# A change to a kernel

A Trainium2 kernel in raw Bass. Each change is traced through the code before it is run; then its result is given, and at the end why.

## The inputs

From the reference program:

~~~python
kernel_name = 'mk_cond_resid_d1_seqx_r2_bb4d94'
~~~

The reference program's inputs, by name, type and shape:

~~~text
x: float32 [64, 128, 512]
fside_16xSxS_0: float32 [16, 128, 128]
cond_64: float32 [64, 64]
mask_BxS_bk0: bool [64, 128]
L0_cond_g_in: float32 [512]
L0_cond_null_attn_bias: float32 [16]
L0_cond_Wq: float32 [512, 1024]
L0_cond_Wkv: float32 [512, 128]
L0_cond_Wo: float32 [1024, 512]
L0_cond_g_out: float32 [512]
~~~

## The kernel

This version passes the check below. Parts that the changes do not touch are left out, as marked.

~~~python
from contextlib import ExitStack
import concourse.bass as bass
from concourse import mybir
F32 = mybir.dt.float32
F32R = mybir.dt.float32r
U8 = mybir.dt.uint8
ALU = mybir.AluOpType
ACT = mybir.ActivationFunctionType
P = 128
B, N, DIM = 64, 128, 512
H, DH = 16, 64
INNER = H * DH
EPS = 1e-5
# ... lines 14 to 19 stand in the diff
GB = 2
TOK = GB * N
GROUPS = B // GB
HC = 4
CB = H // HC
CG = GB * CB
# ... lines 26 to 32 stand in the diff
    2: [("kv", 0, 1)],
    3: [("q", 0, 1)],
    4: [("q", 1, 1), ("v", 0, 1)],
    5: [("q", 2, 1)],
# ... lines 37 to 47 stand in the diff
    x_pairs = x.rearrange("(q r) p d -> q p r d", r=2 * GB)
    out_pairs = out.rearrange("(q r) p d -> q p r d", r=2 * GB)
    mask_pairs = mask.rearrange("(q r) n -> q (r n)", r=2 * GB)
    with ExitStack() as ctx:
        def sb(name, shape, dt=F32):
            return ctx.enter_context(nc.sbuf_tensor(name, shape, dt))
        def psum(name, shape):
# ... lines 55 to 81 stand in the diff
        v_raw = sb("v_raw", [P, TOK])
        keys = sb("keys", [P, 2, GB, 2, N], F32R)
# ... lines 84 to 90 stand in the diff
        w_sum = sb("w_sum", [P, 2, HC])
        w_inv = sb("w_inv", [P, 2, HC])
        w_nrm = sb("w_nrm", [P, 2, HC, N])
        wt_hi, wt_lo = sb("wt_hi", [P, 2, HC, N], F32R), sb("wt_lo", [P, 2, HC, N], F32R)
# ... lines 95 to 112 stand in the diff
        x_copied = [sem(f"x_copied{i}") for i in range(2)]
        stored = [sem(f"stored{i}") for i in range(2)]
# ... lines 115 to 125 stand in the diff
        xt_hi_made = sem("xt_hi_made")
        k_raw_made, v_raw_made = sem("k_raw_made"), sem("v_raw_made")
        k_hi_made, k_lo_made = sem("k_hi_made"), sem("k_lo_made")
        v_hi_made = sem("v_hi_made")
        q_hi_made = sem("q_hi_made")
        s_done, s_low_made, s_read = sem("s_done"), sem("s_low_made"), sem("s_read")
        bias_b_made = sem("bias_b_made")
        exp_made, inv_made, nrm_made = sem("exp_made"), sem("inv_made"), sem("nrm_made")
        wt_done, wt_hi_made, wt_lo_made = sem("wt_done"), sem("wt_hi_made"), sem("wt_lo_made")
        pv_done, o_hi_made, o_lo_made = sem("pv_done"), sem("o_hi_made"), sem("o_lo_made")
        o_done = sem("o_done")
# ... lines 137 to 143 stand in the diff
            eng.wait_ge(s, value)
        def apart(eng):
            eng.sem_inc(waits_taken, 1)
        def run_pairs(eng, body):
            body(0, True, False)
            with eng.Fori(1, PAIRS - 1) as p:
                body(p, False, False)
            body(PAIRS - 1, False, True)
        def steps(last):
            return range(CP + (TAIL if last else 0))
        def live(t, lag, first, last):
            return not (first and t < lag) and t - lag < CP
        def out_batch(p, t, step, first, last):
            back = t // CB - 2
            if t % CB != step or (first and back < 0) or (last and back >= 2 * GB):
                return None
            return 2 * GB * p + back, (t - 2 * CB) % CP
        def front_parts(p, t, first, last):
# ... lines 162 to 168 stand in the diff
        @block.sync
        def _(sp):
            def copy_x(q, k):
                sp.wait_ge(ld_x[k], 16 * (q + 1))
                apart(sp)
                sp.dma_start(x_res[:, k], x_in[:, k]).then_inc(x_copied[k], 16)
            def reload_x(q, k):
                sp.wait_ge(x_copied[k], 16 * q)
                apart(sp)
                sp.wait_ge(xn_made, GB * (2 * q + k - 1))
                apart(sp)
                sp.wait_ge(mask_made, 2 * q + k - 1)
                apart(sp)
                load_x(q, k)
            def load_x(q, k):
# ... lines 184 to 207 stand in the diff
                reload_x(1, k)
            def body(p, copies, loads):
                for k in range(2):
                    for b in range(GB):
                        sp.wait_ge(y_out_made, GB * (2 * p + k) + b + 1)
                        apart(sp)
                        sp.dma_start(out_pairs[p, :, GB * k + b, :], y_out[:, b]).then_inc(stored[b], 16)
                    if copies:
                        copy_x(p + 1, k)
                    if loads:
                        reload_x(p + 2, k)
            with sp.Fori(0, PAIRS - 2) as p:
                body(p, True, True)
            body(PAIRS - 2, True, False)
            body(PAIRS - 1, False, False)
            for b in range(GB):
                sp.wait_ge(stored[b], 16 * GROUPS)
        @block.tensor
        def _(pe):
# ... lines 227 to 240 stand in the diff
                s = t % 2
                wait(pe, nrm_made, n + 1)
                wait(pe, wt_lo_made, n)
                for i in range(HC):
                    mm = pe.transpose(ps_wt[:, i], w_nrm[:, s, i], ident[:])
                mm.then_inc(wt_done, 1)
            def values(n, g, t):
                b, s, slot = t // CB % GB, t % 2, t // CG % 2
# ... lines 249 to 255 stand in the diff
                    mm = pe.matmul(ps_pv[:], v[:, slot, b, odd if par else even], w[:, s, par::2],
                                   start=(j == 0), stop=(j == len(todo) - 1))
                mm.then_inc(pv_done, 1)
            def project_out(n, batch, t):
                b, c, s = t // CB % GB, t % CB, t % 2
                wait(pe, o_lo_made, n + 1)
                if c == 0:
                    wait(pe, y_nrm_made, batch - 1)
                todo = [(o, w, i) for i in range(2) for o, w in ((o_hi, wo_hi), (o_hi, wo_lo), (o_lo, wo_hi))]
                for j, (o, w, i) in enumerate(todo):
                    mm = pe.matmul(ps_o[b][:], o[:, s, i], w[:, 2 * c + i],
                                   start=(c == 0 and j == 0), stop=(c == CB - 1 and j == len(todo) - 1))
                mm.then_inc(o_done, 1)
            def project(ps, f, w_hi, w_lo, cols):
                todo = [(k, w, xt) for k in range(KT) for w, xt in ((w_hi, xt_hi), (w_lo, xt_hi), (w_hi, xt_lo))]
                for j, (k, w, xt) in enumerate(todo):
                    mm = pe.matmul(ps[:, 0:TOK], w[:, k, cols], xt[:, k], start=(j == 0), stop=(j == len(todo) - 1))
                return mm
# ... lines 274 to 280 stand in the diff
                    for j in range(KX * GB):
# ... lines 282 to 288 stand in the diff
                    apart(pe)
                    for b in range(GB):
                        mm = pe.transpose(ps[:, DH * b:DH * (b + 1)], v_raw[DH:P, N * b:N * (b + 1)], ident[DH:P, DH:P])
                else:
# ... lines 293 to 303 stand in the diff
                for t in steps(last):
                    n = CP * p + t
# ... lines 306 to 312 stand in the diff
                        scores(n + 1, 2 * p + (t + 1) // CG, (t + 1) % CP)
                    if live(t, LAG_PV, first, last):
                        values(n - LAG_PV, 2 * p + (t - LAG_PV) // CG, (t - LAG_PV) % CP)
                    for f, slot, kind, i in front_parts(p, t, first, last):
                        front(f, kind, i)
            run_pairs(pe, body)
        @block.vector
        def _(dve):
# ... lines 321 to 339 stand in the diff
                s = t % 2
                wait(dve, exp_made, n + 1)
                wait(dve, nrm_made, n - 1)
                nc.vector.reciprocal(w_inv[:, s], w_sum[:, s]).then_inc(inv_made, 1)
            def weights_lo(n, t):
                s = t % 2
                wait(dve, wt_hi_made, n + 1)
                wait(dve, pv_done, n - 1)
                nc.vector.tensor_tensor(wt_lo[:, s], ps_wt[:], wt_hi[:, s].bitcast(F32),
                                        ALU.subtract).then_inc(wt_lo_made, 1)
            def heads_lo(n, t):
# ... lines 351 to 353 left out
                nc.vector.scalar_tensor_tensor(out=o_lo[:, s], in0=ps_pv[:], scalar=nv_col[:, 0:1],
                                               in1=o_hi[:, s].bitcast(F32), op0=ALU.add,
                                               op1=ALU.subtract).then_inc(o_lo_made, 1)
# ... lines 357 to 359 left out
                wait(dve, y_mv_made, batch)
                nc.vector.bn_stats(y_stats[:, b], ps_o[b][:]).then_inc(y_stat_made, 1)
                wait(dve, y_stat_made, batch + 1)
                wait(dve, y_shift_made, batch - 1)
                apart(dve)
                nc.vector.bn_aggr(y_mv[:, b], y_stats[:, b]).then_inc(y_mv_made, 1)
            def x_stats_of(f, k):
                wait(dve, ld_x[k], 8 * (f - k) + 16)
# ... lines 368 to 386 stand in the diff
                                        ALU.add).then_inc(mask_made, 1)
            def front(f, slot, kind, i):
                use = USE[kind, i]
                ps = ps_proj[use % 2]
                if kind == "x":
                    wait(dve, xt_hi_made, KT * f + KX * (i + 1))
                    for j in range(KX):
                        k = KX * i + j
                        ins = nc.vector.scalar_tensor_tensor(
# ... lines 396 to 413 stand in the diff
                                            ps[:, 0:GB * DH].rearrange("p (b d) -> p b d", b=GB),
                                            v_hi[:, slot, :, DH:2 * DH].bitcast(F32), ALU.subtract
                                            ).then_inc(proj_read, 1)
                else:
                    for half in range(2):
                        up, across = slice(DH * half, DH * (half + 1)), slice(DH * (1 - half), DH * (2 - half))
                        wait(dve, q_hi_made, 2 * QT * f + 2 * i + half + 1)
                        ins = nc.vector.tensor_tensor(q_sb[across, slot, 2 * i + half], ps[up, 0:TOK],
                                                      q_sb[up, slot, 2 * i + half].bitcast(F32), ALU.subtract)
                    ins.then_inc(proj_read, 1)
            def keys_lo(f, slot):
                wait(dve, k_hi_made, 2 * f + 2)
                for half in range(2):
                    ins = nc.vector.tensor_tensor(
                        keys[DH * half:DH * (half + 1), slot, :, 1], k_raw[:].rearrange("p (b n) -> p b n", b=GB),
                        keys[0:DH, slot, :, 0].bitcast(F32), ALU.subtract)
                ins.then_inc(k_lo_made, 1)
            for z in (v_hi, v_lo):
                nc.vector.memset(z[:, :, :, 0:DH].bitcast(F32), 0.0)
# ... lines 433 to 466 stand in the diff
                    if t < CP:
                        logits(n, 2 * p + t // CG, t)
                    if live(t, LAG_SUM, first, last):
                        inverse(n - LAG_SUM, t - LAG_SUM)
# ... lines 471 to 477 stand in the diff
                        keys_lo(2 * p + t // CG + 1, (t // CG + 1) % 2)
                    if done := out_batch(p, t, STEP_OUT_STATS, first, last):
                        out_stats(*done)
                    if not last:
# ... lines 482 to 488 stand in the diff
            def weights_hi(n, t):
                s = t % 2
                wait(act, wt_done, n + 1)
                wait(act, pv_done, n - 1)
                nc.scalar.copy(wt_hi[:, s], ps_wt[:]).then_inc(wt_hi_made, 1)
            def exponentials(n, t):
                s = t % 2
                wait(act, nrm_made, n - 1)
                wait(act, inv_made, n - 1)
                for j in range(HC):
                    if j % 2 == 0:
                        wait(act, s_read, 2 * n + j // 2 + 1)
                    ins = nc.scalar.activation(w_exp[:, s, j], logit[:, s, j], ACT.Exp, bias=neg_max[:, s, j:j + 1],
                                               scale=-1.0, accum_out=w_sum[:, s, j:j + 1])
                ins.then_inc(exp_made, 1)
            def heads_hi(n, t):
                s = t % 2
                wait(act, pv_done, n + 1)
                wait(act, o_done, n - 1)
                nc.scalar.activation(o_hi[:, s], ps_pv[:], ACT.Identity, bias=nv_col[:, 0:1]).then_inc(o_hi_made, 1)
            def out_norm(batch, t):
                b = t // CB % GB
                wait(act, y_shift_made, batch + 1)
# ... lines 512 to 517 stand in the diff
                if kind == "x":
                    wait(act, proj_done, USES * f + use + 1)
                    for j in range(KX):
                        k = KX * i + j
# ... lines 522 to 527 stand in the diff
                                       k_raw[:].rearrange("p (b n) -> p b n", b=GB)).then_inc(k_hi_made, 1)
                elif kind == "v":
                    wait(act, proj_done, USES * f + use + 1)
                    nc.scalar.copy(v_hi[:, slot, :, DH:2 * DH],
                                   ps[:, 0:GB * DH].rearrange("p (b d) -> p b d", b=GB)).then_inc(v_hi_made, 1)
                else:
                    wait(act, proj_done, USES * f + use + 1)
                    for half in range(2):
# ... lines 536 to 553 stand in the diff
                    if live(t, LAG_HEADS, first, last):
                        heads_hi(n - LAG_HEADS, t - LAG_HEADS)
                    for f, slot, kind, i in front_parts(p, t - 1, first, last):
                        front(f, slot, kind, i)
                    if live(t, LAG_T, first, last):
                        weights_hi(n - LAG_T, t - LAG_T)
                    if done := out_batch(p, t, STEP_OUT_NORM, first, last):
# ... lines 561 to 566 stand in the diff
            def masked_bias(n, g, t):
# ... lines 568 to 574 stand in the diff
            def normalize(n, t):
                s = t % 2
                wait(pool, inv_made, n + 1)
                wait(pool, wt_done, n - 1)
                nc.gpsimd.tensor_tensor(w_nrm[:, s], w_exp[:, s, :, 0:N],
                                        w_inv[:, s].unsqueeze(2).to_broadcast([P, HC, N]),
                                        ALU.mult).then_inc(nrm_made, 1)
            def x_rstd_of(f):
                wait(pool, x_mv_made, GB * (f + 1))
                wait(pool, x_rstd_made, f)
                nc.gpsimd.tensor_tensor(x_var[:], x_mv[:, :, 1], eps_col[:], ALU.add).then_inc(x_var_made, 1)
# ... lines 586 to 591 stand in the diff
                wait(pool, y_mv_made, batch + 1)
                wait(pool, y_nrm_made, batch - 1)
                nc.gpsimd.tensor_tensor(y_var[:, c], y_mv[:, b, 1:2], eps_col[:, 0:1], ALU.add).then_inc(y_var_made, 1)
                wait(pool, y_var_made, batch + 1)
                nc.gpsimd.tensor_tensor(y_rstd[:, c], y_var[:, c], pow_col[:, 0:1], ALU.pow).then_inc(y_rstd_made, 1)
                wait(pool, y_rstd_made, batch + 1)
                apart(pool)
                nc.gpsimd.tensor_scalar(y_shift[:, c], y_mv[:, b, 0:1], -1.0, y_rstd[:, c], ALU.mult,
                                        ALU.mult).then_inc(y_shift_made, 1)
            def residual(batch, p, t):
                slot, b = t // CG % 2, t // CB % GB
                wait(pool, y_nrm_made, batch + 1)
                nc.gpsimd.tensor_tensor(y_nrm[:, b], y_nrm[:, b], gout_row[:], ALU.mult).then_inc(y_g_made, 1)
                wait(pool, y_g_made, batch + 1)
                if b == 0:
                    wait(pool, x_copied[slot], 16 * (p + 1))
                wait(pool, stored[b], stored_before(batch, b))
                nc.gpsimd.tensor_tensor(y_out[:, b], y_nrm[:, b], x_res[:, slot, b], ALU.add).then_inc(y_out_made, 1)
            def stored_before(batch, b):
                return 8 * (batch - b)
            nc.gpsimd.memset(ident[:], 0.0).then_inc(ident_zero, 1)
            pool.wait_ge(ident_zero, 1)
            nc.gpsimd.affine_select(out=ident[:], in_=ident[:], compare_op=ALU.not_equal, fill=1.0, base=0,
# ... lines 615 to 626 stand in the diff
                    if live(t, LAG_SUM, first, last):
                        normalize(n - LAG_SUM, t - LAG_SUM)
                    if t < CP and not (last and t == CP - 1):
                        masked_bias(n + 1, 2 * p + (t + 1) // CG, (t + 1) % CP)
                    if not last and t % CG == STEP_STATS:
                        x_rstd_of(2 * p + t // CG + 2)
                    if done := out_batch(p, t, STEP_OUT_STATS, first, last):
                        y_scale(*done)
                    if done := out_batch(p, t, STEP_OUT_ADD, first, last):
# ... lines 636 to 639 left out
def kernel(**inputs):
# ... lines 641 to 646 left out
    for name in _INS:
        a = _np.ascontiguousarray(inputs[name])
        arrays[f"in_{name}_dram"] = a
        args.append(nc.dram_tensor(f"in_{name}_dram", a.shape, _mybir.dt.from_np(a.dtype), kind="ExternalInput").ap())
    out = nc.dram_tensor("out_dram", (B, N, DIM), F32, kind="ExternalOutput").ap()
# ... lines 652 to 654 left out
~~~

## The check

Each version is built for the chip and then run in the instruction-level simulator with its race detector on. The run must end, and the outputs must be finite and agree with the reference within bounds. A version can fail by a data race, a semaphore race, a deadlock, NaN or inf, wrong values, a read of memory that it has not written, or a refusal by the build. The simulator fills memory that was never written with NaN and refuses most reads of bytes that still belong to an earlier tile. The race detector takes semaphore waits and drains, with what follows from them, as order. Queue order serves between TensorE's matmuls and transposes, except in the row-tile case below; on another engine it does not order a compute instruction's write after an earlier compute instruction's read, whatever the distance. It also counts as data races, when nothing orders them, two engines on one PSUM bank and 32-partition quadrant, reads included; two matmuls from different row tiles of one tiling mode into one bank and quadrant; and two Pool instructions in which different Q7 cores both read or both write the same 16 partitions, the cores being counted from each operand's start partition. A wait on an engine's compute instruction covers its earlier compute instructions. Most reads of SBUF or PSUM bytes last written under another tensor's name are refused, padding included.

## Change 1, to the kernel above

~~~diff
--- before.py
+++ after.py
@@ -14,6 +14,7 @@
 SCALE = DH ** -0.5
 MASKED = 1e38
 KT = DIM // P
+WP = 4
 KX = 2
 XT = KT // KX
 OT = INNER // P
@@ -26,7 +27,7 @@
 PAIRS = GROUPS // 2
 CP = 2 * CG
 QT = INNER // P
-LAG_SUM, LAG_T, LAG_PV, LAG_HEADS, LAG_O = 1, 2, 3, 4, 4
+LAG_SUM, LAG_T, LAG_PV, LAG_HEADS, LAG_O = 1, 2, 3, 4, 5
 FRONT = {
     0: [("q", 6, 0), ("q", 7, 0)],
     1: [("x", 0, 1), ("x", 1, 1)],
@@ -37,11 +38,14 @@
     6: [("q", 3, 1), ("q", 4, 1)],
     7: [("q", 5, 1)],
 }
-STEP_K_LO = 4
+STEP_K_LO = 5
 USE = {part[:2]: j for j, part in enumerate(sorted((part for parts in FRONT.values() for part in parts),
                                                    key=lambda part: -part[2]))}
 USES = len(USE)
-STEP_STATS, STEP_XN = 4, 6
+READ = {part: j for j, part in enumerate(part for part in USE if part[0] != "kv")}
+READS = len(READ)
+PROLOGUE = [(kind, i) for kind, i in USE if (kind, i, 0) not in FRONT[0]]
+STEP_STATS, STEP_XN = 3, 4
 STEP_OUT_STATS, STEP_OUT_NORM, STEP_OUT_ADD = 0, 1, 2
 TAIL = CB + STEP_OUT_ADD + 1
 def attention_block(nc, x, attn_bias, null_kv, mask, g_in, null_bias, wq, wkv, wo, g_out, out):
@@ -55,27 +59,37 @@
             return ctx.enter_context(nc.psum_tensor(name, shape, F32))
         def sem(name):
             return ctx.enter_context(nc.semaphore(name))
+        small = sb("small", [P, 64])
+        columns = iter(range(64))
+        def cols(width, rows=P):
+            first = [next(columns) for _ in range(width)][0]
+            return small[0:rows, first:first + width]
         ident = sb("ident", [P, P])
         wq_hi, wq_lo = sb("wq_hi", [P, KT, INNER], F32R), sb("wq_lo", [P, KT, INNER], F32R)
         wkv_hi, wkv_lo = sb("wkv_hi", [P, KT, 2 * DH], F32R), sb("wkv_lo", [P, KT, 2 * DH], F32R)
         wo_hi, wo_lo = sb("wo_hi", [P, OT, DIM], F32R), sb("wo_lo", [P, OT, DIM], F32R)
-        w_raw = sb("w_raw", [P, KT * INNER])
+        w_raw = sb("w_raw", [P, WP, KT * INNER // WP])
         bias_c = sb("bias_c", [P, H, N])
         nb_row = sb("nb_row", [P, H])
-        gin_col = sb("gin_col", [P, KT])
+        gin_col = cols(KT)
         gout_row = sb("gout_row", [P, DIM])
-        nk_col = sb("nk_col", [DH, 1])
-        nv_col = sb("nv_col", [P, 1])
-        eps_col = sb("eps_col", [P, 2])
-        pow_col = sb("pow_col", [P, 2])
+        nk_col = cols(1, rows=DH)
+        k_shift = cols(1, rows=DH)
+        nv_col = cols(1)
+        v_shift = cols(1)
+        minus_one = cols(2)
+        eps_col = cols(2)
+        pow_col = cols(2)
         x_in = sb("x_in", [P, 2, GB, DIM])
         x_res = sb("x_res", [P, 2, GB, DIM])
         mask_u8 = sb("mask_u8", [P, 2, GB, N], U8)
         mask_add = sb("mask_add", [P, 2, GB, N])
         x_stats = sb("x_stats", [P, GB, 6])
         x_mv = sb("x_mv", [P, GB, 2])
-        x_var = sb("x_var", [P, GB])
-        x_rstd = sb("x_rstd", [P, GB])
+        x_var = cols(GB)
+        x_rstd = cols(GB)
+        x_mr = cols(GB)
+        x_shift = cols(GB)
         xn = sb("xn", [P, GB, DIM])
         xt_hi, xt_lo = sb("xt_hi", [P, KT, TOK], F32R), sb("xt_lo", [P, KT, TOK], F32R)
         k_raw = sb("k_raw", [DH, TOK])
@@ -84,7 +98,7 @@
         v_hi, v_lo = sb("v_hi", [P, 2, GB, 3 * DH], F32R), sb("v_lo", [P, 2, GB, 3 * DH], F32R)
         q_sb = sb("q_sb", [P, 2, H, TOK], F32R)
         bias_b = sb("bias_b", [P, 2, HC, N])
-        s_low = sb("s_low", [P, 2, 2, N])
+        s_low = sb("s_low", [P, HC, N])
         logit = sb("logit", [P, 2, HC, N + 1])
         neg_max = sb("neg_max", [P, 2, HC])
         w_exp = sb("w_exp", [P, 2, HC, N + 1])
@@ -95,18 +109,19 @@
         o_hi, o_lo = sb("o_hi", [P, 2, 2, N], F32R), sb("o_lo", [P, 2, 2, N], F32R)
         y_stats = sb("y_stats", [P, 2, 6])
         y_mv = sb("y_mv", [P, 2, 2])
-        y_var = sb("y_var", [P, 2])
-        y_rstd = sb("y_rstd", [P, 2])
-        y_shift = sb("y_shift", [P, 2])
+        y_var = cols(2)
+        y_rstd = cols(2)
+        y_shift = cols(2)
         y_nrm = sb("y_nrm", [P, 2, DIM])
         y_out = sb("y_out", [P, 2, DIM])
-        ps_s = [psum(f"ps_s{i}", [P, 2, 2, N]) for i in range(2)]
+        ps_s = psum("ps_s", [P, HC, 2, N])
         ps_wt = psum("ps_wt", [P, HC, N])
         ps_pv = psum("ps_pv", [P, 2, N])
         ps_proj = [psum(f"ps_proj{i}", [P, 512]) for i in range(2)]
         ps_o = [psum(f"ps_o{i}", [P, DIM]) for i in range(2)]
         ld_const = sem("ld_const")
-        ld_wkv, ld_wq, ld_wo = sem("ld_wkv"), sem("ld_wq"), sem("ld_wo")
+        ld_wkv = sem("ld_wkv")
+        ld_wq, ld_wo = [sem(f"ld_wq{i}") for i in range(WP)], [sem(f"ld_wo{i}") for i in range(WP)]
         ld_bias = sem("ld_bias")
         ld_x = [sem(f"ld_x{i}") for i in range(2)]
         ld_mask = [sem(f"ld_mask{i}") for i in range(2)]
@@ -115,11 +130,14 @@
         ident_zero, ident_made = sem("ident_zero"), sem("ident_made")
         filled = sem("filled")
         waits_taken = sem("waits_taken")
-        w_hi_made, w_lo_made = sem("w_hi_made"), sem("w_lo_made")
+        wkv_hi_made, wkv_lo_made = sem("wkv_hi_made"), sem("wkv_lo_made")
+        wq_hi_made, wq_lo_made, wo_hi_made = sem("wq_hi_made"), sem("wq_lo_made"), sem("wo_hi_made")
+        wo_lo_by_dve, wo_lo_by_pool = sem("wo_lo_by_dve"), sem("wo_lo_by_pool")
+        shifts_made = sem("shifts_made")
         bias_shifted, bias_made = sem("bias_shifted"), sem("bias_made")
         mask_made = sem("mask_made")
-        x_stat_made, x_mv_made, x_var_made, x_rstd_made = (sem("x_stat_made"), sem("x_mv_made"),
-                                                           sem("x_var_made"), sem("x_rstd_made"))
+        x_stat_made, x_mv_made, x_var_made = sem("x_stat_made"), sem("x_mv_made"), sem("x_var_made")
+        x_rstd_made, x_mr_made, x_shift_made = sem("x_rstd_made"), sem("x_mr_made"), sem("x_shift_made")
         xn_made = sem("xn_made")
         proj_done = sem("proj_done")
         proj_read = sem("proj_read")
@@ -137,7 +155,14 @@
         y_stat_made, y_mv_made, y_var_made, y_rstd_made, y_shift_made = (
             sem("y_stat_made"), sem("y_mv_made"), sem("y_var_made"), sem("y_rstd_made"), sem("y_shift_made"))
         y_nrm_made, y_g_made, y_out_made = sem("y_nrm_made"), sem("y_g_made"), sem("y_out_made")
-        CONST_LOADS = 8
+        CONST_LOADS = 6
+        wkv_raw = w_nrm[:, 0].rearrange("p h n -> p (h n)")
+        def wq_piece(w, i):
+            return w[:, :, INNER // WP * i:INNER // WP * (i + 1)]
+        def wo_piece(w, i):
+            return w[:, OT // WP * i:OT // WP * (i + 1)]
+        def raw_piece(i, k):
+            return w_raw[:, i].rearrange("p (k n) -> p k n", k=k)
         def wait(eng, s, value):
             if isinstance(value, int) and value <= 0:
                 return
@@ -162,7 +187,7 @@
             if (first and t < 0) or t >= CP:
                 return
             for kind, i, ahead in FRONT[t % CG]:
-                if first and t < CG and ahead == 0 or last and t // CG + ahead == 2:
+                if last and t // CG + ahead == 2:
                     continue
                 yield 2 * p + t // CG + ahead, (t // CG + ahead) % 2, kind, i
         block = ctx.enter_context(nc.Block())
@@ -184,24 +209,24 @@
                 sp.dma_start(x_in[:, k], x_pairs[q, :, GB * k:GB * (k + 1), :]).then_inc(ld_x[k], 16)
                 sp.dma_start(mask_u8[:, k].rearrange("p b n -> p (b n)"),
                              mask_pairs[q, TOK * k:TOK * (k + 1)].partition_broadcast(P)).then_inc(ld_mask[k], 16)
+            load_x(0, 0)
+            sp.dma_start(wkv_raw.rearrange("p (k n) -> p k n", k=KT),
+                         wkv.rearrange("(k p) n -> p k n", p=P)).then_inc(ld_wkv, 16)
             sp.dma_start(gin_col[:], g_in.rearrange("(k p) -> p k", p=P),
                          allow_slow_non_contiguous=True).then_inc(ld_const, 16)
-            load_x(0, 0)
-            sp.dma_start(w_raw[:, 0:KT * 2 * DH].rearrange("p (k n) -> p k n", k=KT),
-                         wkv.rearrange("(k p) n -> p k n", p=P)).then_inc(ld_wkv, 16)
+            sp.dma_start(nk_col[:], null_kv[0].rearrange("(d o) -> d o", o=1)).then_inc(ld_const, 16)
+            for half in range(2):
+                sp.dma_start(nv_col[DH * half:DH * (half + 1)],
+                             null_kv[1].rearrange("(d o) -> d o", o=1)).then_inc(ld_const, 16)
+            for i in range(WP):
+                sp.dma_start(raw_piece(i, KT), wq_piece(wq.rearrange("(k p) n -> p k n", p=P), i)).then_inc(ld_wq[i], 16)
+            sp.dma_start(nb_row[:], null_bias.partition_broadcast(P)).then_inc(ld_const, 16)
+            sp.dma_start(gout_row[:], g_out.partition_broadcast(P)).then_inc(ld_const, 16)
+            sp.dma_start(bias_c[:], attn_bias.rearrange("h i j -> i h j")).then_inc(ld_bias, 16)
             load_x(0, 1)
-            sp.dma_start(gout_row[:], g_out.partition_broadcast(P)).then_inc(ld_const, 16)
-            sp.dma_start(nb_row[:], null_bias.partition_broadcast(P)).then_inc(ld_const, 16)
-            sp.dma_start(nk_col[:], null_kv[0].rearrange("(d o) -> d o", o=1)).then_inc(ld_const, 16)
-            sp.dma_start(nv_col[0:DH], null_kv[1].rearrange("(d o) -> d o", o=1)).then_inc(ld_const, 16)
-            sp.dma_start(nv_col[DH:P], null_kv[1].rearrange("(d o) -> d o", o=1)).then_inc(ld_const, 16)
-            sp.dma_start(bias_c[:], attn_bias.rearrange("h i j -> i h j")).then_inc(ld_bias, 16)
-            sp.wait_ge(w_lo_made, 1)
-            sp.dma_start(w_raw[:].rearrange("p (k n) -> p k n", k=KT),
-                         wq.rearrange("(k p) n -> p k n", p=P)).then_inc(ld_wq, 16)
-            sp.wait_ge(w_lo_made, 2)
-            sp.dma_start(w_raw[:].rearrange("p (k n) -> p k n", k=OT),
-                         wo.rearrange("(k p) n -> p k n", p=P)).then_inc(ld_wo, 16)
+            for i in range(WP):
+                sp.wait_ge(wq_lo_made, i + 1)
+                sp.dma_start(raw_piece(i, OT // WP), wo_piece(wo.rearrange("(k p) n -> p k n", p=P), i)).then_inc(ld_wo[i], 16)
             for k in range(2):
                 copy_x(0, k)
             for k in range(2):
@@ -227,14 +252,14 @@
             def scores(n, g, t):
                 b, c, slot = t // CB % GB, t % CB, t // CG
                 if b == 0:
-                    wait(pe, proj_read, USES * g + USE["q", HC // 2 * (c + 1) - 1] + 1)
+                    wait(pe, proj_read, READS * g + READ["q", HC // 2 * (c + 1) - 1] + 1)
                     if c == 0:
                         wait(pe, k_lo_made, g + 1)
                 for u in range(2):
                     wait(pe, s_read, 2 * n + u - 1)
                     for i in range(2):
                         h = HC * c + 2 * u + i
-                        mm = pe.matmul(ps_s[u][:, i].rearrange("p a n -> p (a n)"), q_sb[:, slot, h, N * b:N * (b + 1)],
+                        mm = pe.matmul(ps_s[:, 2 * u + i].rearrange("p a n -> p (a n)"), q_sb[:, slot, h, N * b:N * (b + 1)],
                                        keys[:, slot, b].rearrange("p a n -> p (a n)"), start=True, stop=True)
                     mm.then_inc(s_done, 1)
             def weights_t(n, t):
@@ -249,7 +274,7 @@
                 wait(pe, wt_lo_made, n + 1)
                 wait(pe, o_lo_made, n)
                 if t % CG == 0:
-                    wait(pe, proj_read, USES * g + USE["v", 0] + 1)
+                    wait(pe, proj_read, READS * g + READ["v", 0] + 1)
                 even, odd = slice(DH, 3 * DH), slice(0, 2 * DH)
                 todo = [(v, w, par) for v, w in ((v_hi, wt_hi), (v_lo, wt_hi), (v_hi, wt_lo)) for par in range(2)]
                 for j, (v, w, par) in enumerate(todo):
@@ -274,7 +299,11 @@
             def front(f, kind, i):
                 use = USE[kind, i]
                 ps = ps_proj[use % 2]
-                wait(pe, proj_read, USES * f + use - 1)
+                before, part = f + (use - 2) // USES, list(USE)[(use - 2) % USES]
+                if part[0] == "kv":
+                    wait(pe, v_raw_made, before + 1)
+                else:
+                    wait(pe, proj_read, READS * before + READ[part] + 1)
                 if kind == "x":
                     if i == 0:
                         wait(pe, xn_made, GB * (f + 1))
@@ -282,7 +311,7 @@
                         k, b = KX * i + j // GB, j % GB
                         mm = pe.transpose(ps[:, N * j:N * (j + 1)], xn[:, b, P * k:P * (k + 1)], ident[:])
                 elif kind == "kv":
-                    wait(pe, proj_read, USES * f + XT)
+                    wait(pe, proj_read, READS * f + XT)
                     mm = project(ps, f, wkv_hi, wkv_lo, slice(0, 2 * DH))
                 elif kind == "v":
                     wait(pe, v_raw_made, f + 1)
@@ -293,11 +322,11 @@
                     mm = project(ps, f, wq_hi, wq_lo, slice(P * i, P * (i + 1)))
                 mm.then_inc(proj_done, 1)
             pe.wait_ge(ident_made, 1)
-            for kind, i in USE:
+            for kind, i in PROLOGUE:
                 if kind == "kv":
-                    pe.wait_ge(w_lo_made, 1)
-                if kind == "q" and i == 0:
-                    pe.wait_ge(w_lo_made, 2)
+                    pe.wait_ge(wkv_lo_made, 1)
+                if kind == "q":
+                    pe.wait_ge(wq_lo_made, i * WP // QT + 1)
                 front(0, kind, i)
             scores(0, 0, 0)
             def body(p, first, last):
@@ -306,7 +335,8 @@
                     if live(t, LAG_T, first, last):
                         weights_t(n - LAG_T, t - LAG_T)
                     if first and t == LAG_O:
-                        pe.wait_ge(w_lo_made, 3)
+                        pe.wait_ge(wo_lo_by_dve, WP // 2)
+                        pe.wait_ge(wo_lo_by_pool, WP // 2)
                     if live(t, LAG_O, first, last):
                         project_out(n - LAG_O, 2 * GB * p + (t - LAG_O) // CB, (t - LAG_O) % CP)
                     if t + 1 < CP + (not last):
@@ -321,19 +351,17 @@
             def logits(n, g, t):
                 b, c, s = t // CB % GB, t % CB, t % 2
                 wait(dve, bias_b_made, n + 1)
-                for u in range(2):
-                    wait(dve, s_done, 2 * n + u + 1)
-                    wait(dve, s_read, 2 * n + u - 1)
-                    nc.vector.tensor_tensor(s_low[:, u], ps_s[u][:, :, 1], bias_b[:, s, 2 * u:2 * u + 2],
-                                            ALU.add).then_inc(s_low_made, 1)
+                wait(dve, s_done, 2 * n + 2)
+                wait(dve, s_read, 2 * n)
+                nc.vector.tensor_tensor(s_low[:], ps_s[:, :, 1], bias_b[:, s], ALU.add).then_inc(s_low_made, 1)
                 wait(dve, exp_made, n - 1)
                 for u in range(2):
-                    wait(dve, s_low_made, 2 * n + u + 1)
+                    wait(dve, s_low_made, n + 1)
                     apart(dve)
                     for i in range(2):
                         j = 2 * u + i
                         ins = nc.vector.tensor_tensor_reduce(
-                            logit[:, s, j, 0:N], ps_s[u][:, i, 0], s_low[:, u, i], -1.0, 0.0, ALU.add, ALU.min,
+                            logit[:, s, j, 0:N], ps_s[:, j, 0], s_low[:, j], -1.0, 0.0, ALU.add, ALU.min,
                             neg_max[:, s, j:j + 1])
                     ins.then_inc(s_read, 1)
             def inverse(n, t):
@@ -368,19 +396,12 @@
                 for b in range(GB):
                     wait(dve, x_mv_made, GB * f + b - 1)
                     nc.vector.bn_stats(x_stats[:, b], x_in[:, k, b]).then_inc(x_stat_made, 1)
-                wait(dve, x_rstd_made, f)
-                wait(dve, xn_made, GB * f)
+                wait(dve, x_shift_made, f)
                 for b in range(GB):
                     wait(dve, x_stat_made, GB * f + b + 1)
                     apart(dve)
                     nc.vector.bn_aggr(x_mv[:, b], x_stats[:, b]).then_inc(x_mv_made, 1)
-            def x_norm(f, k):
-                wait(dve, x_rstd_made, f + 1)
-                wait(dve, x_mv_made, GB * (f + 1))
-                wait(dve, proj_done, USES * (f - 1) + XT)
-                for b in range(GB):
-                    nc.vector.tensor_scalar(xn[:, b], x_in[:, k, b], x_mv[:, b, 0:1], x_rstd[:, b:b + 1],
-                                            ALU.subtract, ALU.mult).then_inc(xn_made, 1)
+            def mask_of(f, k):
                 wait(dve, ld_mask[k], 8 * (f - k) + 16)
                 wait(dve, bias_b_made, CG * (f - 1))
                 nc.vector.tensor_scalar(mask_add[:, k], mask_u8[:, k], MASKED, -MASKED, ALU.mult,
@@ -396,18 +417,6 @@
                             out=xt_lo[:, k], in0=ps[:, TOK * j:TOK * (j + 1)], scalar=gin_col[:, k:k + 1],
                             in1=xt_hi[:, k].bitcast(F32), op0=ALU.mult, op1=ALU.subtract)
                     ins.then_inc(proj_read, 1)
-                elif kind == "kv":
-                    wait(dve, proj_done, USES * f + use + 1)
-                    wait(dve, k_lo_made, f)
-                    wait(dve, k_hi_made, 2 * f)
-                    nc.vector.tensor_scalar(k_raw[:], ps[0:DH, 0:TOK], nk_col[:, 0:1], SCALE, ALU.subtract,
-                                            ALU.mult).then_inc(k_raw_made, 1)
-                    wait(dve, proj_done, USES * (f - 1) + USE["v", 0] + 1)
-                    nc.vector.tensor_scalar(v_raw[DH:P, :], ps[DH:P, 0:TOK], nv_col[DH:P, 0:1], None,
-                                            ALU.subtract).then_inc(v_raw_made, 1)
-                    wait(dve, v_raw_made, f + 1)
-                    wait(dve, k_raw_made, f + 1)
-                    dve.sem_inc(proj_read, 1)
                 elif kind == "v":
                     wait(dve, v_hi_made, f + 1)
                     nc.vector.tensor_tensor(v_lo[:, slot, :, DH:2 * DH],
@@ -433,34 +442,42 @@
                 nc.vector.memset(z[:, :, :, 2 * DH:3 * DH].bitcast(F32), 0.0)
             nc.vector.memset(eps_col[:], EPS)
             nc.vector.memset(pow_col[:], -0.5)
+            nc.vector.memset(minus_one[:], -1.0)
             nc.vector.memset(logit[:, :, :, N:N + 1], 0.0).then_inc(filled, 1)
             x_stats_of(0, 0)
-            x_norm(0, 0)
-            dve.wait_ge(ld_wkv, 16)
-            dve.wait_ge(w_hi_made, 1)
-            nc.vector.tensor_tensor(wkv_lo[:].rearrange("p k n -> p (k n)"), w_raw[:, 0:KT * 2 * DH],
+            dve.wait_ge(wkv_hi_made, 1)
+            nc.vector.tensor_tensor(wkv_lo[:].rearrange("p k n -> p (k n)"), wkv_raw,
                                     wkv_hi[:].rearrange("p k n -> p (k n)").bitcast(F32),
-                                    ALU.subtract).then_inc(w_lo_made, 1)
-            dve.wait_ge(ld_const, 16 * 6)
-            for i in range(XT):
-                front(0, 0, "x", i)
-            x_stats_of(1, 1)
-            x_norm(1, 1)
-            front(0, 0, "kv", 0)
-            keys_lo(0, 0)
-            dve.wait_ge(ld_bias, 16)
-            nc.vector.tensor_tensor(bias_c[:], bias_c[:], nb_row[:].unsqueeze(2).to_broadcast([P, H, N]),
-                                    ALU.subtract).then_inc(bias_shifted, 1)
-            dve.wait_ge(w_hi_made, 2)
-            nc.vector.tensor_tensor(wq_lo[:].rearrange("p k n -> p (k n)"), w_raw[:],
-                                    wq_hi[:].rearrange("p k n -> p (k n)").bitcast(F32),
-                                    ALU.subtract).then_inc(w_lo_made, 1)
-            for kind, i in list(USE)[XT + 1:]:
-                front(0, 0, kind, i)
-            dve.wait_ge(w_hi_made, 3)
-            nc.vector.tensor_tensor(wo_lo[:].rearrange("p k n -> p (k n)"), w_raw[:],
-                                    wo_hi[:].rearrange("p k n -> p (k n)").bitcast(F32),
-                                    ALU.subtract).then_inc(w_lo_made, 1)
+                                    ALU.subtract).then_inc(wkv_lo_made, 1)
+            dve.wait_ge(ld_const, 16 * CONST_LOADS)
+            nc.vector.tensor_scalar(k_shift[:], nk_col[:], -SCALE, None, ALU.mult).then_inc(shifts_made, 1)
+            nc.vector.tensor_scalar(v_shift[:], nv_col[:], -1.0, None, ALU.mult).then_inc(shifts_made, 1)
+            mask_of(0, 0)
+            def wq_low(i):
+                dve.wait_ge(wq_hi_made, i + 1)
+                nc.vector.tensor_tensor(wq_piece(wq_lo, i), raw_piece(i, KT), wq_piece(wq_hi, i).bitcast(F32),
+                                        ALU.subtract).then_inc(wq_lo_made, 1)
+            def wo_low(i):
+                dve.wait_ge(wo_hi_made, i + 1)
+                nc.vector.tensor_tensor(wo_piece(wo_lo, i), raw_piece(i, OT // WP), wo_piece(wo_hi, i).bitcast(F32),
+                                        ALU.subtract).then_inc(wo_lo_by_dve, 1)
+            def shift_bias():
+                dve.wait_ge(ld_bias, 16)
+                nc.vector.tensor_tensor(bias_c[:], bias_c[:], nb_row[:].unsqueeze(2).to_broadcast([P, H, N]),
+                                        ALU.subtract).then_inc(bias_shifted, 1)
+            between = {
+                ("x", 1): lambda: (wq_low(0), wq_low(1)),
+                ("kv", 0): lambda: (keys_lo(0, 0), wq_low(2), shift_bias()),
+                ("q", 0): lambda: wq_low(3),
+                ("q", 1): lambda: (x_stats_of(1, 1), mask_of(1, 1)),
+                ("q", 3): lambda: wo_low(2),
+                ("q", 4): lambda: wo_low(3),
+            }
+            for part in PROLOGUE:
+                if part[0] != "kv":
+                    front(0, 0, *part)
+                if part in between:
+                    between[part]()
             def body(p, first, last):
                 for t in steps(last):
                     n = CP * p + t
@@ -471,7 +488,8 @@
                     if live(t, LAG_HEADS, first, last):
                         heads_lo(n - LAG_HEADS, t - LAG_HEADS)
                     for f, slot, kind, i in front_parts(p, t - 1, first, last):
-                        front(f, slot, kind, i)
+                        if kind != "kv":
+                            front(f, slot, kind, i)
                     if live(t, LAG_T, first, last):
                         weights_lo(n - LAG_T, t - LAG_T)
                     if t < CP and t % CG == STEP_K_LO and not (last and t >= CG):
@@ -482,7 +500,7 @@
                         if t % CG == STEP_STATS:
                             x_stats_of(2 * p + t // CG + 2, t // CG)
                         if t % CG == STEP_XN:
-                            x_norm(2 * p + t // CG + 2, t // CG)
+                            mask_of(2 * p + t // CG + 2, t // CG)
             run_pairs(dve, body)
         @block.scalar
         def _(act):
@@ -512,6 +530,12 @@
                 wait(act, y_out_made, batch - 1)
                 nc.scalar.activation(y_nrm[:, b], ps_o[b][:], ACT.Identity, bias=y_shift[:, b:b + 1],
                                      scale=y_rstd[:, b:b + 1]).then_inc(y_nrm_made, 1)
+            def x_norm(f, k):
+                wait(act, x_shift_made, f + 1)
+                wait(act, proj_done, USES * (f - 1) + XT)
+                for b in range(GB):
+                    nc.scalar.activation(xn[:, b], x_in[:, k, b], ACT.Identity, bias=x_shift[:, b:b + 1],
+                                         scale=x_rstd[:, b:b + 1]).then_inc(xn_made, 1)
             def front(f, slot, kind, i):
                 use = USE[kind, i]
                 ps = ps_proj[use % 2]
@@ -522,6 +546,12 @@
                         nc.scalar.activation(xt_hi[:, k], ps[:, TOK * j:TOK * (j + 1)], ACT.Copy,
                                              scale=gin_col[:, k:k + 1]).then_inc(xt_hi_made, 1)
                 elif kind == "kv":
+                    wait(act, proj_done, USES * f + use + 1)
+                    wait(act, k_lo_made, f)
+                    nc.scalar.activation(k_raw[:], ps[0:DH, 0:TOK], ACT.Identity, bias=k_shift[:, 0:1],
+                                         scale=SCALE).then_inc(k_raw_made, 1)
+                    nc.scalar.activation(v_raw[DH:P, :], ps[DH:P, 0:TOK], ACT.Identity,
+                                         bias=v_shift[DH:P, 0:1]).then_inc(v_raw_made, 1)
                     wait(act, k_raw_made, f + 1)
                     for half in range(2):
                         nc.scalar.copy(keys[DH * half:DH * (half + 1), slot, :, 0],
@@ -536,18 +566,29 @@
                         up = slice(DH * half, DH * (half + 1))
                         nc.scalar.copy(q_sb[up, slot, 2 * i + half], ps[up, 0:TOK]).then_inc(q_hi_made, 1)
             act.wait_ge(ld_wkv, 16)
-            nc.scalar.copy(wkv_hi[:].rearrange("p k n -> p (k n)"), w_raw[:, 0:KT * 2 * DH]).then_inc(w_hi_made, 1)
-            act.wait_ge(ld_const, 16 * 6)
-            for i in range(XT):
-                front(0, 0, "x", i)
-            front(0, 0, "kv", 0)
-            act.wait_ge(ld_wq, 16)
-            nc.scalar.copy(wq_hi[:].rearrange("p k n -> p (k n)"), w_raw[:]).then_inc(w_hi_made, 1)
+            nc.scalar.copy(wkv_hi[:].rearrange("p k n -> p (k n)"), wkv_raw).then_inc(wkv_hi_made, 1)
+            x_norm(0, 0)
+            act.wait_ge(ld_const, 16 * CONST_LOADS)
             act.wait_ge(filled, 1)
-            for kind, i in list(USE)[XT + 1:]:
-                front(0, 0, kind, i)
-            act.wait_ge(ld_wo, 16)
-            nc.scalar.copy(wo_hi[:].rearrange("p k n -> p (k n)"), w_raw[:]).then_inc(w_hi_made, 1)
+            def wq_high(i):
+                act.wait_ge(ld_wq[i], 16)
+                nc.scalar.copy(wq_piece(wq_hi, i), raw_piece(i, KT)).then_inc(wq_hi_made, 1)
+            def wo_high(i):
+                act.wait_ge(ld_wo[i], 16)
+                nc.scalar.copy(wo_piece(wo_hi, i), raw_piece(i, OT // WP)).then_inc(wo_hi_made, 1)
+            between = {
+                ("x", 1): lambda: (wq_high(0), wq_high(1), act.wait_ge(shifts_made, 2)),
+                ("kv", 0): lambda: wq_high(2),
+                ("q", 0): lambda: wq_high(3),
+                ("q", 1): lambda: wo_high(0),
+                ("q", 2): lambda: (wo_high(1), wo_high(2)),
+                ("q", 3): lambda: wo_high(3),
+                ("q", 5): lambda: x_norm(1, 1),
+            }
+            for part in PROLOGUE:
+                front(0, 0, *part)
+                if part in between:
+                    between[part]()
             def body(p, first, last):
                 for t in steps(last):
                     n = CP * p + t
@@ -561,6 +602,8 @@
                         out_norm(*done)
                     if t < CP:
                         exponentials(n, t)
+                    if not last and t % CG == STEP_XN:
+                        x_norm(2 * p + t // CG + 2, t // CG)
             run_pairs(act, body)
         @block.gpsimd
         def _(pool):
@@ -568,7 +611,7 @@
                 slot, b, c, s = t // CG % 2, t // CB % GB, t % CB, t % 2
                 if t % CG == 0:
                     wait(pool, mask_made, g + 1)
-                wait(pool, s_low_made, 2 * (n - 1))
+                wait(pool, s_low_made, n - 1)
                 nc.gpsimd.tensor_tensor(bias_b[:, s], bias_c[:, HC * c:HC * (c + 1)],
                                         mask_add[:, slot, b].unsqueeze(1).to_broadcast([P, HC, N]),
                                         ALU.add).then_inc(bias_b_made, 1)
@@ -586,6 +629,11 @@
                 wait(pool, x_var_made, f + 1)
                 wait(pool, xn_made, GB * f)
                 nc.gpsimd.tensor_tensor(x_rstd[:], x_var[:], pow_col[:], ALU.pow).then_inc(x_rstd_made, 1)
+                wait(pool, x_rstd_made, f + 1)
+                wait(pool, x_shift_made, f)
+                nc.gpsimd.tensor_tensor(x_mr[:], x_mv[:, :, 0], x_rstd[:], ALU.mult).then_inc(x_mr_made, 1)
+                wait(pool, x_mr_made, f + 1)
+                nc.gpsimd.tensor_tensor(x_shift[:], x_mr[:], minus_one[:], ALU.mult).then_inc(x_shift_made, 1)
             def y_scale(batch, t):
                 b = t // CB % GB
                 c = slice(b, b + 1)
@@ -615,12 +663,17 @@
                                     pattern=[[-1, P]], channel_multiplier=1).then_inc(ident_made, 1)
             pool.wait_ge(filled, 1)
             x_rstd_of(0)
-            x_rstd_of(1)
             pool.wait_ge(bias_shifted, 1)
             nc.gpsimd.affine_select(out=bias_c[:], in_=bias_c[:], compare_op=ALU.is_ge, fill=-MASKED, base=0,
                                     pattern=[[0, H], [-1, N]], channel_multiplier=1).then_inc(bias_made, 1)
             pool.wait_ge(bias_made, 1)
             masked_bias(0, 0, 0)
+            for i in range(WP // 2):
+                pool.wait_ge(wo_hi_made, i + 1)
+                nc.gpsimd.tensor_tensor(wo_piece(wo_lo, i), raw_piece(i, OT // WP), wo_piece(wo_hi, i).bitcast(F32),
+                                        ALU.subtract).then_inc(wo_lo_by_pool, 1)
+                if i == 0:
+                    x_rstd_of(1)
             def body(p, first, last):
                 for t in steps(last):
                     n = CP * p + t
~~~

### Trace

1. The diff, hunk by hunk.
 - Constants: `WP = 4`; `LAG_O` 4→5; `STEP_K_LO` 4→5; `STEP_STATS, STEP_XN` 4, 6 → 3, 4; new `READ`, `READS`, `PROLOGUE`.
 - Allocation: `small` [P, 64] carved by `cols`; `w_raw` in four pieces; `s_low` a single buffer; `ps_s` one two-bank tensor.
 - Semaphores: per-piece `ld_wq`, `ld_wo`; split hi/lo counters; `shifts_made`, `x_mr_made`, `x_shift_made`; `wkv_raw` laid over `w_nrm[:, 0]`.
 - `front_parts` no longer skips q6, q7 of group 0.
 - SP: new load order and four-piece weight loads.
 - PE: `scores`, `values`, `front` use `READS`; the prologue is shortened.
 - DVE: `logits` has one s_low add; `x_norm` becomes `mask_of`; kv reads are removed; the prologue is interleaved.
 - ACT: takes `x_norm` and the kv evacuation, with pieced weight copies.
 - Pool: `masked_bias` waits on `n - 1`; `x_rstd_of` also makes `x_mr` and `x_shift`; two `wo_lo` pieces.

2. Columns of `small`. gin 4, nk, k_shift, nv, v_shift 1 each, three constants 2 each, four x columns 2 each, three y columns 2 each: 4+4+6+8+6 = 28 of 64. The `ld_const` loads are gin, nk, nv twice, nb, gout, which is 6 and equals `CONST_LOADS`. DVE and ACT wait for all 96. `minus_one` is set before the memset that raises `filled`, and Pool waits for `filled`. Closed.

3. Does the `wkv_raw` alias collide with `normalize(0)`? It holds KT*2*DH = 512 elements, as does `w_nrm[:, 0]`, and under the same tensor name. ACT reads it first, and DVE reads it after `dve.wait_ge(wkv_hi_made, 1)`. `normalize(0)` waits for `inv_made` 1, a DVE instruction later than both. Closed.

4. Weight pieces. w_raw piece i is 1024 elements: [4, 256] for wq, [2, 512] for wo. SP overwrites it after `sp.wait_ge(wq_lo_made, i + 1)`, and DVE raised that after waiting for `wq_hi_made`. PE asks for piece `i * WP // QT`, which is i // 2; 128-wide columns in 256-wide pieces agree. For wo, PE waits for two increments from DVE and two from Pool at t = 5, before the first `project_out`. Closed.

5. Counts of the front. `USE` runs x0, x1, kv, q0, q1, v, q2, q3, q4, q5, q6, q7 (USES 12); `READ` drops kv (READS 11). Bank reuse is two uses back: use 0 of f waits for q6 of f−1, which is 11(f−1)+10; use 4 (q1) reuses the kv bank and waits for `v_raw_made` f+1, raised by ACT after both kv reads. `PROLOGUE` holds uses 0 to 9; q6 and q7 follow at t = 0, ahead of x of f = 1 at t = 1. `scores(3)` is issued at PE t = 2, after them. The counts agree.

6. kv on ACT. `k_raw` is rewritten after `k_lo_made` f; `v_raw` after proj_done 12f+3, later in PE order than the v transposes of f−1. The result SCALE*ps − SCALE*nk matches the old arithmetic. `shifts_made` 2 is awaited after ("x", 1), before kv. Closed.

7. The x chain. `x_shift` = −mean·rstd, and ACT forms rstd·x + shift. `x_rstd_of(f)` waits for `xn_made` GB*f before rewriting x_rstd and hence x_shift; x_mr waits for `x_shift_made` f. `bn_aggr` rewrites x_mv only after `x_shift_made` f, after both Pool reads. Closed.

8. Does one `ps_s` tensor make an unordered PSUM access? Head pair u sits at byte 2048u, its own bank. `scores(n)` waits for `s_read` 2n−1 and 2n; the two-bank s_low read of n−1 precedes both on DVE and is itself waited for through `s_low_made`. DVE waits for `s_done` 2n+2 before reading both banks. s_low is rewritten after `s_read` 2n. Closed.

9. Prologue waits. Pool needs `bias_shifted` (DVE after kv), `mask_made` 1 (before x), `wo_hi_made` 1 (ACT after q1) and `x_mv_made` 4 (DVE after q1). ACT's `x_norm(1, 1)` after q5 waits for Pool's `x_shift_made` 2, reachable from those. DVE `wo_low(2)` needs `wo_hi_made` 3, from ACT after q2. No cycle is found, so the loop is entered.

10. Question: with `STEP_XN` at 4, can `mask_of` get its wait at that step? CB = 4, CG = 8. At p = 0, t = 4 DVE calls `mask_of(2, 0)`, containing `wait(dve, bias_b_made, CG * (f - 1))`, i.e. bias_b_made ≥ 8. That asks for masked_bias(0) through masked_bias(7), every reader of mask slot 0 in group 0.

11. Pool's side: `masked_bias(n)` holds `wait(pool, s_low_made, n - 1)`. For n = 7 it needs `s_low_made` 6. `logits` raises `s_low_made` once per step, so 6 means logits(0) to logits(5). DVE at t = 4 has issued logits(0) to logits(4), giving at most 5; logits(5) comes at t = 5, behind the blocked wait.

12. The stall in values: with s_low_made = 5, Pool can finish masked_bias(6) (needs 5), so bias_b_made reaches 7. DVE wants 8. Pool wants s_low_made 6 for the eighth. DVE waits on Pool and Pool on DVE. No other instruction raises either semaphore.

13. Check against the old constant: at `STEP_XN` 6 DVE has run logits(0) to logits(6), giving 14 under the old two-per-step count, while masked_bias(7) asked for `2 * (n - 1)` = 12. That was satisfied; the earliest possible step is 5. The new count halves both sides consistently, so the moved step alone closes the cycle.

14. Could timing avoid it? The DVE code order is fixed: `logits` at the top of step 4, `mask_of` at its end, logits(5) in the next step. The guard `if not last` is true for p = 0. The stall is met on every schedule.

15. Remaining places. `STEP_STATS` 3: `x_stats_of(2, 0)` needs ld_x[0] ≥ 32, from a reload gated by `xn_made` 2 and `mask_made` 1, both available. `LAG_O` 5: heads_hi(m) waits for o_done m−1, issued by PE at t = m+3, before its own step m+4. `STEP_K_LO` 5 precedes PE's need at t = 7.

16. Forecast: no earlier race or refused operand was found. The certain fault is the cycle of steps 10 to 12: DVE at p = 0, t = 4 waits for bias_b_made 8 while Pool's eighth bias waits for s_low_made 6. The run should hang there.

Verdict before the run: it deadlocks (chance of passing: 2 in 100).

### Result

The version deadlocked.

~~~text
DeadlockException: Deadlock detected!
simulate(): machine quiescent with 22 timeline(s) still parked — deadlock:
  core 0 I-110: parked on SemWait { wait: SyncWait { sync_type: semaphore, id: 171, ant_name: Some("y_out_made"), wait_mode: sem_ge_reg, wait_value: None, wait_reg: Some("SP_tmp_107") }, receive_overhead_ns: 0 }
  core 0 I-2768: parked on SemWait { wait: SyncWait { sync_type: semaphore, id: 153, ant_name: Some("bias_b_made"), wait_mode: sem_ge_imm, wait_value: Some(8), wait_reg: None }, receive_overhead_ns: 7 }
  core 0 I-4463: parked on SemWait { wait: SyncWait { sync_type: semaphore, id: 152, ant_name: Some("s_read"), wait_mode: sem_ge_imm, wait_value: Some(11), wait_reg: None }, receive_overhead_ns: 8 }
  core 0 I-513: parked on SemWait { wait: SyncWait { sync_type: semaphore, id: 152, ant_name: Some("s_read"), wait_mode: sem_ge_imm, wait_value: Some(11), wait_reg: None }, receive_overhead_ns: 29 }
[cut]
~~~

## Trying a fix

Steps 10 to 12 found this fault. The parked `bias_b_made` wait for 8 is DVE's `mask_of(2, 0)`; both `s_read` waits for 11 need `logits(5)` behind it. Only the mask must move, to step 6, since Pool's `normalize(5)`, ahead of `masked_bias(7)`, needs `inverse(5)`.

~~~diff
--- before.py
+++ after.py
@@ -46,5 +46,5 @@
 READS = len(READ)
 PROLOGUE = [(kind, i) for kind, i in USE if (kind, i, 0) not in FRONT[0]]
-STEP_STATS, STEP_XN = 3, 4
+STEP_STATS, STEP_XN, STEP_MASK = 3, 4, 6
 STEP_OUT_STATS, STEP_OUT_NORM, STEP_OUT_ADD = 0, 1, 2
 TAIL = CB + STEP_OUT_ADD + 1
@@ -500,5 +500,5 @@
                         if t % CG == STEP_STATS:
                             x_stats_of(2 * p + t // CG + 2, t // CG)
-                        if t % CG == STEP_XN:
+                        if t % CG == STEP_MASK:
                             mask_of(2 * p + t // CG + 2, t // CG)
             run_pairs(dve, body)
~~~

At step 6 DVE has issued `logits(6)` and `inverse(5)`, so Pool can pass `normalize(5)` and issue the eighth bias. Group 1's mask at t = 14 follows the same order, and Pool first needs `mask_made` 3 at t = 15. ACT keeps `x_norm` at step 4, and its inputs come from step 3. No semaphore count or space changes. The remaining risk is a race or wrong value in the steady loop that the hang hid. Chance of passing: 87 in 100.

The patched version passed the check.

The run confirms that moving `mask_of` alone removes the hang and that nothing hidden behind it fails the check; the version was not run on a chip. It cures the fault. It gives up the mask's earlier place and keeps `x_norm` at step 4. The cause's "to step 6" is not the sole choice: by the printed waits step 7 would serve too. "Group 1's mask at t = 14" is wrong: that call is `mask_of(3, 1)`, group 3 in slot 1, giving `mask_made` 4.

## Why change 1 failed

The rule comes from the code: a wait is sure to be met only if everything the producing engine runs before the increment can complete without an instruction behind that wait in the waiting engine's own queue. Before the change, `STEP_XN` at 6 put the mask after the last DVE instruction that Pool needed for the eighth bias. A chip would hang as well (not run): the semaphore waits are the program's own.

The trace in hindsight. Steps 10 and 11 decided it. Step 12 is false in "so bias_b_made reaches 7": Pool stops at 6, because at its t = 5 it first runs `normalize(4)`, which needs `inv_made` 5 from `inverse(4)`, also at DVE's t = 5. Its "Pool wants s_low_made 6" and step 16's "Pool's eighth bias waits for s_low_made 6" thus name a wait Pool never reaches. Step 13 is false in "the earliest possible step is 5": 6 is earliest. The patched version supports the closures in steps 2 to 9 and 15, as it keeps those lines.

To carry over. When a call with a semaphore wait moves earlier in an engine's loop, list everything the producing engine must run in order before that increment, including its other waits, and check that none depends on later instructions of the moved engine.
